# A change to a kernel

A Trainium2 kernel in Tile for eight cores. Each change is traced through the code before it is run; then its result is given, and at the end why.

## The inputs

From the reference program:

~~~python
kernel_name = 'mk_prb_d1_jaxref_r4_e0f608'
~~~

The reference program's inputs, by name, type and shape, before any split over the cores:

~~~text
L0_attn_x: bfloat16 [2, 2048, 512]
L0_attn_qkv_w: bfloat16 [1536, 512]
L0_attn_qkv_norm_w: bfloat16 [512]
L0_attn_proj_w: bfloat16 [512, 512]
L0_attn_proj_norm_w: bfloat16 [512]
L0_attn_norm_w: bfloat16 [512]
L0_attn_s: bfloat16 [16]
L0_ffn_w_gate: bfloat16 [512, 8]
L0_ffn_w_gate_up: bfloat16 [8, 512, 512]
L0_ffn_w_down: bfloat16 [8, 256, 512]
L0_ffn_w_sh_gate_up: bfloat16 [512, 2048]
L0_ffn_w_sh_down: bfloat16 [1024, 512]
~~~

## The kernel

This version passes the check below. Parts that the changes do not touch are left out, as marked.

~~~python
import numpy as np
from concourse import mybir, bass
from concourse.libnrt import ArmIdentity
from concourse.kernels.custom_comms.operand import get_peer_info
BF = mybir.dt.bfloat16
F32 = mybir.dt.float32
U32 = mybir.dt.uint32
U16 = mybir.dt.uint16
A = mybir.AluOpType
AF = mybir.ActivationFunctionType
X = mybir.AxisListType.X
ET = mybir.EngineType
C0, C1, C2 = 128, 64, 320
CAP = 8 * (C0 + C1)
EPS32 = float(np.finfo(np.float32).eps)
# ... lines 16 to 18 left out
def kernel(tc, ins, outs):
# ... lines 20 to 23 left out
    V, S, P, T = nc.vector, nc.scalar, nc.gpsimd, nc.tensor
# ... lines 25 to 32 left out
    with contextlib.ExitStack() as es:
        cp = es.enter_context(tc.sbuf_pool(name="const", bufs=1))
        wk = es.enter_context(tc.sbuf_pool(name="work", bufs=2))
        ps = es.enter_context(tc.psum_pool(name="ps", bufs=8))
        def bank(dt=F32, cols=512):
            t = ps.tile([128, cols], dt, name="pb")
            return t
        xt = [cp.tile([128, 512], BF, name=f"x{i}") for i in range(4)]
        for i in range(4):
            (nc.sync if i % 2 == 0 else nc.scalar).dma_start(out=xt[i][:], in_=x[0, i * 128:(i + 1) * 128, :])
        wg = cp.tile([128, 4, 8], BF, name="wg")
        nc.scalar.dma_start(out=wg[:], in_=ins["L0_ffn_w_gate"].rearrange("(k p) e -> p k e", p=128))
        sbf = cp.tile([128, 16], BF, name="sbf")
        nc.scalar.dma_start(out=sbf[:], in_=ins["L0_attn_s"][None, :].to_broadcast([128, 16]))
        wsg = [cp.tile([128, 2, 4, 512], BF, name=f"wsg{i}", tag=f"ev{i}") for i in range(2)]
        shg = ins["L0_ffn_w_sh_gate_up"].rearrange("(k p) f -> p k f", p=128)
        qn = cp.tile([128, 12, 512], BF, name="qn", tag="ev2")
        pn = cp.tile([128, 4, 512], BF, name="pn", tag="s2")
# ... lines 51 to 60 stand in the diff
        nc.sync.dma_start(out=ptab[:], in_=tabd[bass.ds(pid, 1), :].to_broadcast([128, 16]))
        nrm = cp.tile([128, 3, 4], BF, name="nrm")
        for n, key in enumerate(("L0_attn_qkv_norm_w", "L0_attn_norm_w", "L0_attn_proj_norm_w")):
            nc.sync.dma_start(out=nrm[:, n, :], in_=ins[key].rearrange("(k p) -> p k", p=128),
                                allow_slow_non_contiguous=True)
        nc.sync.dma_start(out=pn[:], in_=ins["L0_attn_proj_w"].rearrange("(o p) i -> p o i", p=128))
        xg = tc.dram_tile([4096, 512], BF, name="xg")
        eo = tc.dram_tile([4096, 512], BF, name="eo")
        zero = cp.tile([128, 512], BF, name="zero", tag="s3")
        V.memset(zero[:], 0.0)
        nc.sync.dma_start(out=xg[0:CAP, :].rearrange("(n p) c -> p n c", p=128),
                          in_=zero[:].unsqueeze(1).to_broadcast([128, CAP // 128, 512]))
# ... lines 73 to 75 left out
        wsd = cp.tile([128, 8, 512], BF, name="wsd")
        for e in range(8):
            nc.sync.dma_start(out=weg[e], in_=ins["L0_ffn_w_gate_up"][e].rearrange("(k p) f -> p k f", p=128))
        for e in range(8):
            nc.sync.dma_start(out=wed[e][:], in_=ins["L0_ffn_w_down"][e].rearrange("(k p) f -> p k f", p=128))
        nc.sync.dma_start(out=wsd[:], in_=ins["L0_ffn_w_sh_down"].rearrange("(k p) f -> p k f", p=128))
        ones_b = cp.tile([128, 128], BF, name="ones_b")
        V.memset(ones_b[:], 1.0)
# ... lines 84 to 89 stand in the diff
        P.iota(diff[:], pattern=[[1, 128]], base=0, channel_multiplier=-1, allow_small_or_imprecise_dtypes=True)
        iota8 = cp.tile([128, 8], F32, name="iota8")
        P.iota(iota8[:], pattern=[[1, 8]], base=0, channel_multiplier=0, allow_small_or_imprecise_dtypes=True)
        iota_t = cp.tile([128, 128], F32, name="iota_t")
        P.iota(iota_t[:], pattern=[[1, 128]], base=0, channel_multiplier=0, allow_small_or_imprecise_dtypes=True)
        rev = cp.tile([128, 1], F32, name="rev")
        P.iota(rev[:], pattern=[[0, 1]], base=128, channel_multiplier=-1, allow_small_or_imprecise_dtypes=True)
        utri = cp.tile([128, 128], BF, name="utri")
        P.affine_select(out=utri[:], in_=ones_b[:], pattern=[[1, 128]], compare_op=A.is_gt,
# ... lines 99 to 113 stand in the diff
        xn = cp.tile([128, 4, 512], BF, name="xn", tag="xn")
        for i in range(4):
            pt = bank(BF, 512)
            for k in range(4):
                T.transpose(pt[:, k * 128:(k + 1) * 128], xt[i][:, k * 128:(k + 1) * 128], ident[:])
            S.copy(out=xT[:, :, i * 128:(i + 1) * 128], in_=pt[:].rearrange("p (k t) -> p k t", k=4))
        for i in range(4):
            V.tensor_scalar(out=xn[:, i, :], in0=xt[i][:], scalar1=rstd[:, i:i + 1], scalar2=nmr[:, i:i + 1],
                            op0=A.mult, op1=A.add)
            pt = bank(BF, 512)
            for k in range(4):
                T.transpose(pt[:, k * 128:(k + 1) * 128], xn[:, i, k * 128:(k + 1) * 128], ident[:])
            V.tensor_copy(out=xnT[:, :, i * 128:(i + 1) * 128], in_=pt[:].rearrange("p (k t) -> p k t", k=4))
        pr = bank()
        for i in range(4):
            for k in range(4):
                T.matmul(pr[:, i * 8:(i + 1) * 8], lhsT=xT[:, k, i * 128:(i + 1) * 128], rhs=wg[:, k, :],
                         start=(k == 0), stop=(k == 3))
        prc = bank()
        for k in range(4):
            T.matmul(prc[:, 0:8], lhsT=ones_b[:], rhs=wg[:, k, :], start=(k == 0), stop=(k == 3))
        wgs = cp.tile([128, 8], F32, name="wgs")
        S.copy(out=wgs[:], in_=prc[:, 0:8])
        lg = cp.tile([128, 4, 8], F32, name="lg")
        mx = cp.tile([128, 4, 8], F32, name="mx")
        mi = cp.tile([128, 4, 8], U32, name="mi")
        mif = cp.tile([128, 4, 2], F32, name="mif")
        for i in range(4):
            t1 = wk.tile([128, 8], F32, name="t1")
            V.tensor_scalar(out=t1[:], in0=wgs[:], scalar1=nmr[:, i:i + 1], scalar2=None, op0=A.mult)
            V.scalar_tensor_tensor(out=lg[:, i, :], in0=pr[:, i * 8:(i + 1) * 8], scalar=rstd[:, i:i + 1],
# ... lines 145 to 150 stand in the diff
        sel = cp.tile([128, 4, 8], BF, name="sel")
        V.tensor_tensor(out=sel[:], in0=oh[:, :, 0, :], in1=oh[:, :, 1, :], op=A.add)
        selc = cp.tile([128, 5, 8], BF, name="selc")
        V.memset(selc[:, 0, :], 0.0)
        for i in range(4):
            V.tensor_tensor(out=selc[:, i + 1, :], in0=selc[:, i, :], in1=sel[:, i, :], op=A.add)
        prk = bank()
        T.matmul(prk[:, 0:32], lhsT=utri[:], rhs=sel[:].rearrange("p i e -> p (i e)"), start=True, stop=False)
        T.matmul(prk[:, 0:32], lhsT=ones_b[:], rhs=selc[:, 0:4, :].rearrange("p i e -> p (i e)"), start=False, stop=True)
        T.matmul(prk[:, 32:40], lhsT=ones_b[:], rhs=selc[:, 4, :], start=True, stop=True)
        steps = cp.tile([128, 3, 8], F32, name="steps")
        V.tensor_scalar(out=steps[:, 0, :], in0=iota8[:], scalar1=float(C0), scalar2=None, op0=A.mult)
        V.tensor_scalar(out=steps[:, 1, :], in0=iota8[:], scalar1=float(C1 - C0), scalar2=float(8 * C0 - C0), op0=A.mult, op1=A.add)
        V.tensor_scalar(out=steps[:, 2, :], in0=iota8[:], scalar1=float(C2 - C1), scalar2=float(8 * C1 - C1), op0=A.mult, op1=A.add)
# ... lines 165 to 167 left out
        def stp(n):
            return steps[:, n, :].unsqueeze(1).to_broadcast([128, 4, 8])
        V.tensor_tensor(out=rk[:], in0=rv, in1=stp(0), op=A.add)
        V.scalar_tensor_tensor(out=rr[:], in0=rv, scalar=float(C0), in1=stp(1), op0=A.is_ge, op1=A.mult)
        V.tensor_tensor(out=rk[:], in0=rk[:], in1=rr[:], op=A.add)
        V.scalar_tensor_tensor(out=rr[:], in0=rv, scalar=float(C0 + C1), in1=stp(2), op0=A.is_ge, op1=A.mult)
        V.tensor_tensor(out=rk[:], in0=rk[:], in1=rr[:], op=A.add)
        V.tensor_tensor(out=oh[:], in0=oh[:], in1=rk[:].unsqueeze(2).to_broadcast([128, 4, 2, 8]), op=A.mult)
        posf = cp.tile([128, 4, 2], F32, name="posf")
        V.tensor_reduce(out=posf[:], in_=oh[:], axis=X, op=A.add)
        pos = cp.tile([128, 8], U32, name="pos")
        V.tensor_copy(out=pos[:], in_=posf[:].rearrange("p i n -> p (i n)"))
        posc = cp.tile([128, 8], U32, name="posc")
        V.tensor_scalar(out=posc[:], in0=posf[:].rearrange("p i n -> p (i n)"), scalar1=float(CAP - 1), scalar2=None, op0=A.min)
        cmax = cp.tile([128, 1], F32, name="cmax")
        V.tensor_reduce(out=cmax[:], in_=prk[:, 32:40], axis=X, op=A.max)
        ovf = cp.tile([128, 1], U32, name="ovf")
        V.tensor_scalar(out=ovf[:], in0=cmax[:], scalar1=float(C0 + C1), scalar2=None, op0=A.is_gt)
        scat = []
        for i in range(4):
            for n in range(2):
                b = P.indirect_dma_start(out=xg[:, :], out_offset=bass.IndirectOffsetOnAxis(ap=pos[:, 2 * i + n:2 * i + n + 1], axis=0),
                                         in_=xn[:, i, :], in_offset=None)
# ... lines 191 to 229 stand in the diff
        S.activation(out=th[:], in_=dl[:], func=AF.Tanh, scale=0.5)
        w12 = cp.tile([128, 2, 4], F32, name="w12")
        P.tensor_scalar(out=w12[:, 0, :], in0=th[:], scalar1=0.5, scalar2=0.5, op0=A.mult, op1=A.add)
        P.tensor_scalar(out=w12[:, 1, :], in0=th[:], scalar1=-0.5, scalar2=0.5, op0=A.mult, op1=A.add)
        nrmf = cp.tile([128, 3, 4], F32, name="nrmf")
        P.tensor_copy(out=nrmf[:], in_=nrm[:])
        npw = cp.tile([128, 4], F32, name="npw")
        P.tensor_tensor(out=npw[:], in0=nrmf[:, 1, :], in1=nrmf[:, 2, :], op=A.mult)
        nrm2 = cp.tile([128, 4, 2], BF, name="nrm2")
        P.memset(nrm2[:], 1.0)
        P.tensor_tensor(out=nrm2[:, :, 1], in0=nrmf[:, 1, :], in1=nrmf[:, 1, :], op=A.mult)
        for k in range(4):
            V.tensor_scalar(out=hT[:, k, :], in0=xnT[:, k, :], scalar1=nrmf[:, 0, k:k + 1], scalar2=None, op0=A.mult)
        csq = cp.tile([128, 4], F32, name="csq")
        V.tensor_tensor(out=csq[:], in0=rstd[:], in1=rstd[:], op=A.mult)
# ... lines 245 to 300 stand in the diff
        kl = cp.tile([128, 4, 512], BF, name="kl", tag="s3")
        for g in range(4):
            pq = bank()
            for k in range(4):
                T.matmul(pq[:], lhsT=qT_w[:, k, 512 + g * 128:512 + (g + 1) * 128], rhs=hT[:, k, :],
                         start=(k == 0), stop=(k == 3))
            S.copy(out=kT[:, g, :], in_=pq[:])
        for i in range(4):
            pv = bank()
            for k in range(4):
                T.matmul(pv[:], lhsT=hT[:, k, i * 128:(i + 1) * 128], rhs=qT_w[:, k, 1024:1536],
                         start=(k == 0), stop=(k == 3))
            S.activation(out=vn[:, i, :], in_=pv[:], func=AF.Copy, scale=csq[:, i:i + 1])
        Lst = cp.tile([128, 5, 4, 32], F32, name="Lst")
        P.memset(Lst[:, 0, :, :], 0.0)
        for i in range(4):
            pt = bank(BF, 512)
            for g in range(4):
                T.transpose(pt[:, g * 128:(g + 1) * 128], kT[:, g, i * 128:(i + 1) * 128], ident[:])
# ... lines 320 to 325 stand in the diff
                         rhs=vn[:, i, g * 128:(g + 1) * 128], start=True, stop=True)
            tmp = wk.tile([128, 4, 32], F32, name="tmp")
            V.tensor_tensor(out=tmp[:], in0=Lst[:, i, :, :], in1=lamn(1).unsqueeze(2).to_broadcast([128, 4, 32]), op=A.mult)
            for j in range(4):
                sl = slice(32 * j, 32 * j + 32)
                V.tensor_tensor(out=Lst[sl, i + 1, :, :], in0=tmp[sl, :, :],
                                in1=pk[sl, :].rearrange("p (g c) -> p g c", g=4)[:, :, 32 * j:32 * j + 32], op=A.add)
        Fst = cp.tile([128, 128], F32, name="Fst")
        V.tensor_copy(out=Fst[:], in_=Lst[:, 4, :, :].rearrange("p g e -> p (g e)"))
        Sall = cp.tile([128, 8, 128], F32, name="Sall")
        inv = {ArmIdentity(k, n=128).logical: ArmIdentity(k, n=128).pa for k in range(128)}
# ... lines 337 to 352 stand in the diff
            return b
        stores = []
        def expert_pair(p):
            xm = wk.tile([128, 2, 512], BF, name="xm")
            xo = wk.tile([128, 512], BF, name="xo")
            after_scatter(nc.sync.dma_start(out=xm[:], in_=xg[2 * p * C0:(2 * p + 2) * C0, :].rearrange("(e s) c -> s e c", e=2)))
            after_scatter(nc.sync.dma_start(out=xo[:], in_=xg[8 * C0 + 2 * p * C1:8 * C0 + (2 * p + 2) * C1, :]))
            xgT = wk.tile([128, 4, 2, C0 + C1], BF, name="xgT")
            pt = bank(BF, 1024)
            for k in range(4):
                for e in range(2):
                    T.transpose(pt[:, (2 * k + e) * 128:(2 * k + e + 1) * 128], xm[:, e, k * 128:(k + 1) * 128], ident[:])
            S.copy(out=xgT[:, :, :, 0:C0], in_=pt[:].rearrange("p (k e s) -> p k e s", k=4, e=2))
            pt = bank(BF, 512)
            for k in range(4):
                T.transpose(pt[:, k * 128:(k + 1) * 128], xo[:, k * 128:(k + 1) * 128], ident[:])
            V.tensor_copy(out=xgT[:, :, :, C0:C0 + C1], in_=pt[:].rearrange("p (k e s) -> p k e s", k=4, e=2))
            act = wk.tile([128, 2, 2, C0 + C1], BF, name="act")
            for e in range(2):
                pg, pu = bank(), bank()
                for f in range(2):
                    for k in range(4):
                        T.matmul(pg[:, f * 192:(f + 1) * 192], lhsT=weg[2 * p + e][:, k, f * 128:(f + 1) * 128],
                                 rhs=xgT[:, k, e, :], start=(k == 0), stop=(k == 3))
                for f in range(2):
                    for k in range(4):
                        T.matmul(pu[:, f * 192:(f + 1) * 192], lhsT=weg[2 * p + e][:, k, 256 + f * 128:256 + (f + 1) * 128],
                                 rhs=xgT[:, k, e, :], start=(k == 0), stop=(k == 3))
                sg = wk.tile([128, 2, 192], BF, name="sge")
                S.activation(out=sg[:], in_=pg[:, 0:384].rearrange("p (f s) -> p f s", f=2), func=AF.Silu)
                V.tensor_tensor(out=act[:, e, :, :], in0=sg[:], in1=pu[:, 0:384].rearrange("p (f s) -> p f s", f=2), op=A.mult)
            em = wk.tile([128, 2, 512], BF, name="em")
            for e in range(2):
                po = bank()
                for f in range(2):
                    T.matmul(po[:], lhsT=act[:, e, f, 0:C0], rhs=wed[2 * p + e][:, f, :], start=(f == 0), stop=(f == 1))
                if e == 0:
                    S.copy(out=em[:, e, :], in_=po[:])
                else:
                    V.tensor_copy(out=em[:, e, :], in_=po[:])
            stores.append(nc.sync.dma_start(out=eo[2 * p * C0:(2 * p + 2) * C0, :].rearrange("(e s) c -> s e c", e=2), in_=em[:]))
            po = bank()
            for e in range(2):
                for f in range(2):
                    T.matmul(po[64 * e:64 * e + 64, :], lhsT=act[:, e, f, C0:C0 + C1], rhs=wed[2 * p + e][:, f, :],
                             start=(f == 0), stop=(f == 1), skip_group_check=True)
            eov = wk.tile([128, 512], BF, name="eov", bufs=1)
            S.copy(out=eov[:], in_=po[:])
            stores.append(nc.sync.dma_start(out=eo[8 * C0 + 2 * p * C1:8 * C0 + (2 * p + 2) * C1, :], in_=eov[:]))
        Sin = cp.tile([128, 4, 32], F32, name="Sin")
        oTw = cp.tile([128, 4, 512], BF, name="oTw", tag="s1")
        osq = cp.tile([128, 4, 512], BF, name="osq", tag="s2")
        sbds = [cp.tile([128, 4, 128], BF, name=f"sbd{i}") for i in range(2)]
        for t in sbds:
            P.memset(t[:], 0.0)
        def attn_in():
            sm = cp.tile([128, 8, 4, 32], F32, name="sm", tag="s3")
            V.tensor_tensor(out=sm[:], in0=Sall[:].rearrange("p r (g e) -> p r g e", g=4),
# ... lines 411 to 424 stand in the diff
                for j in range(4):
                    sl = slice(32 * j, 32 * j + 32)
                    T.matmul(pbs[j][:, g * 128:(g + 1) * 128], lhsT=kT[sl, g, tk], rhs=qT[sl, g, tk],
# ... lines 428 to 435 stand in the diff
                         start=(g == 0), stop=False, skip_group_check=True)
            for g in range(4):
                for j in range(4):
                    h = 4 * g + j
                    T.matmul(po[32 * j:32 * j + 32, g * 128:(g + 1) * 128], lhsT=vn[:, i, h * 32:(h + 1) * 32],
                             rhs=pts[j][:, g, :], start=False, stop=(g == 3), skip_group_check=True)
# ... lines 442 to 509 stand in the diff
                ca = wk.tile([128, 4], F32, name="ca", bufs=1)
                for n, c in ((0, cb), (1, ca)):
                    V.tensor_scalar(out=c[:], in0=mif[:, :, n], scalar1=float(e), scalar2=None, op0=A.is_equal)
                    V.tensor_tensor(out=c[:], in0=c[:], in1=w12[:, n, :], op=A.mult)
                V.tensor_tensor(out=cb[:], in0=cb[:], in1=ca[:], op=A.add)
# ... lines 515 to 546 stand in the diff
                peer = get_peer_info(arm.pa, dst)
                cc.remote_dma(every[i][:, r, :], fin, remote_sem=cc.sems[i], pid=peer.peer_pid,
                              routing_id=peer.peer_routing_id, dma_engine_mask=peer.peer_dma_mask)
                if r == 0:
                    tot = sum(bin(get_peer_info(inv[arm.logical + q], dst).peer_dma_mask).count("1") for q in range(8))
                    cc.wait_inc(cc.sems[i], tot, acquire=[every[i][:]])
                    nc.sync.dma_start(out=arms_out[i], in_=every[i][:])
~~~

## The check

Each version is built for the chip and then run in the instruction-level simulator with its race detector on. The run must end, and the outputs must be finite and agree with the reference within bounds. A version can fail by a data race, a semaphore race, a deadlock, NaN or inf, wrong values, a read of memory that it has not written, or a refusal by the build. The simulator fills memory that was never written with NaN and refuses most reads of bytes that still belong to an earlier tile. Tile gives a tile its slot at its first write; tiles of one tag take their slots in the order in which the code first writes them, while other ready work may be reordered; a deadlock over slots is found when the kernel is built. The race detector takes semaphore waits and drains, with what follows from them, as order. Queue order serves between TensorE's matmuls and transposes, except in the row-tile case below; on another engine it does not order a compute instruction's write after an earlier compute instruction's read, whatever the distance. It also counts as data races, when nothing orders them, two engines on one PSUM bank and 32-partition quadrant, reads included; two matmuls from different row tiles of one tiling mode into one bank and quadrant; and two Pool instructions in which different Q7 cores both read or both write the same 16 partitions, the cores being counted from each operand's start partition. A wait on an engine's compute instruction covers its earlier compute instructions. Most reads of SBUF or PSUM bytes last written under another tensor's name are refused, padding included.

## Change 1, to the kernel above

~~~diff
--- before.py
+++ after.py
@@ -51,10 +51,10 @@
         qv = ins["L0_attn_qkv_w"].rearrange("(o p) i -> p o i", p=128)
         def ld_wsg(i):
             nc.sync.dma_start(out=wsg[i % 2][:, i // 2], in_=shg[:, :, i * 512:(i + 1) * 512])
+        for h in (1, 2, 0):
+            nc.sync.dma_start(out=qn[:, h * 4:(h + 1) * 4, :], in_=qv[:, h * 4:(h + 1) * 4, :])
         ld_wsg(0)
         ld_wsg(2)
-        for h in range(2):
-            nc.sync.dma_start(out=qn[:, h * 6:(h + 1) * 6, :], in_=qv[:, h * 6:(h + 1) * 6, :])
         ld_wsg(1)
         ld_wsg(3)
         ptab = cp.tile([128, 16], F32, name="ptab")
@@ -84,6 +84,8 @@
         ident = cp.tile([128, 128], BF, name="ident")
         P.affine_select(out=ident[:], in_=ones_b[:], pattern=[[-1, 128]], compare_op=A.is_equal,
                         fill=0.0, base=0, channel_multiplier=1)
+        ones_f = cp.tile([128, 128], F32, name="ones_f")
+        V.memset(ones_f[:], 1.0)
         neghalf = cp.tile([128, 4], F32, name="neghalf")
         V.memset(neghalf[:], -0.5)
         diff = cp.tile([128, 128], F32, name="diff")
@@ -99,15 +101,17 @@
                         fill=0.0, base=0, channel_multiplier=-1)
         st = cp.tile([128, 4, 6], F32, name="st")
         mv = cp.tile([128, 4, 2], F32, name="mv")
-        for i in range(4):
-            V.bn_stats(out=st[:, i, :], in_=xt[i][:])
-            V.bn_aggr(out=mv[:, i, :], in_=st[:, i, :])
         ve = cp.tile([128, 4], F32, name="ve")
-        V.tensor_scalar(out=ve[:], in0=mv[:, :, 1], scalar1=1e-5, scalar2=None, op0=A.add)
         rstd = cp.tile([128, 4], F32, name="rstd")
-        P.tensor_tensor(out=rstd[:], in0=ve[:], in1=neghalf[:], op=A.pow)
         nmr = cp.tile([128, 4], F32, name="nmr")
-        V.scalar_tensor_tensor(out=nmr[:], in0=mv[:, :, 0], scalar=-1.0, in1=rstd[:], op0=A.mult, op1=A.mult)
+        for h in range(2):
+            sl = slice(2 * h, 2 * h + 2)
+            for i in (2 * h, 2 * h + 1):
+                V.bn_stats(out=st[:, i, :], in_=xt[i][:])
+                V.bn_aggr(out=mv[:, i, :], in_=st[:, i, :])
+            V.tensor_scalar(out=ve[:, sl], in0=mv[:, sl, 1], scalar1=1e-5, scalar2=None, op0=A.add)
+            P.tensor_tensor(out=rstd[:, sl], in0=ve[:, sl], in1=neghalf[:, sl], op=A.pow)
+            V.scalar_tensor_tensor(out=nmr[:, sl], in0=mv[:, sl, 0], scalar=-1.0, in1=rstd[:, sl], op0=A.mult, op1=A.mult)
         xT = cp.tile([128, 4, 512], BF, name="xT", tag="s1")
         xh = cp.tile([128, 2, 4, 512], BF, name="xh", tag="xh")
         xnT, hT = xh[:, 0], xh[:, 1]
@@ -145,6 +149,90 @@
                                    in1=t1[:], op0=A.mult, op1=A.add)
             V.max_with_indices(out_max=mx[:, i, :], out_indices=mi[:, i, :], in_=lg[:, i, :])
         V.tensor_copy(out=mif[:], in_=mi[:, :, 0:2])
+        wm = cp.tile([128, 2], F32, name="wm")
+        thr = cp.tile([128, 4], F32, name="thr")
+        qT_w = cp.tile([128, 4, 1536], BF, name="qT_w", tag="qT_w")
+        pT_w = cp.tile([128, 4, 512], BF, name="pT_w", tag="xn")
+        asum = cp.tile([128, 8], F32, name="asum")
+        def quant_in(src, no, dst, col, order, on_v):
+            for m, o in enumerate(order):
+                sl = src[:, o:o + 2, :].rearrange("p o i -> p (o i)")
+                pt = bank(BF, 1024)
+                for k in range(4):
+                    for oo in range(2):
+                        T.transpose(pt[:, (k * 2 + oo) * 128:(k * 2 + oo + 1) * 128], src[:, o + oo, k * 128:(k + 1) * 128], ident[:])
+                ptv = pt[:].rearrange("p (k c) -> p k c", k=4)
+                if m in on_v:
+                    S.copy(out=dst[:, :, o * 128:(o + 2) * 128], in_=ptv)
+                    V.tensor_reduce(out=asum[:, col + m:col + m + 1], in_=sl, axis=X, op=A.add, apply_absolute_value=True)
+                else:
+                    V.tensor_copy(out=dst[:, :, o * 128:(o + 2) * 128], in_=ptv)
+                    scr = wk.tile([128, 1024], BF, name="tb", bufs=1)
+                    S.activation(out=scr[:], in_=sl, func=AF.Abs, accum_out=asum[:, col + m:col + m + 1])
+        def quant_mean(n, no, col):
+            asm = cp.tile([128, 1], F32, name=f"asm{n}")
+            V.tensor_reduce(out=asm[:], in_=asum[:, col:col + no // 2], axis=X, op=A.add)
+            pm = bank()
+            T.matmul(pm[:, 0:1], lhsT=ones_f[:], rhs=asm[:], start=True, stop=True)
+            V.tensor_scalar(out=wm[:, n:n + 1], in0=pm[:, 0:1], scalar1=1.0 / (no * 65536), scalar2=1e-5,
+                            op0=A.mult, op1=A.max)
+            for m in range(2):
+                V.tensor_scalar(out=thr[:, 2 * n + m:2 * n + m + 1], in0=wm[:, n:n + 1], scalar1=0.5 - m, scalar2=None, op0=A.mult)
+        def quant_out(n, dst, cs):
+            for c in cs:
+                sl = dst[:, :, c:c + 256]
+                ta = wk.tile([128, 4, 256], BF, name="ta")
+                tb = wk.tile([128, 4, 256], BF, name="tb", bufs=1)
+                V.tensor_scalar(out=ta[:], in0=sl, scalar1=thr[:, 2 * n:2 * n + 1], scalar2=None, op0=A.is_gt)
+                V.tensor_scalar(out=tb[:], in0=sl, scalar1=thr[:, 2 * n + 1:2 * n + 2], scalar2=None, op0=A.is_lt)
+                V.tensor_tensor(out=sl, in0=ta[:], in1=tb[:], op=A.subtract)
+        quant_in(qn, 12, qT_w, 0, (4, 6, 8, 10, 0, 2), (0, 3))
+        nsb = cp.tile([128, 16], F32, name="nsb")
+        P.tensor_scalar(out=nsb[:], in0=sbf[:], scalar1=-1.0, scalar2=None, op0=A.mult)
+        nsp = cp.tile([128, 4], F32, name="nsp")
+        for j in range(4):
+            P.tensor_copy(out=nsp[32 * j:32 * j + 32, :], in_=nsb[32 * j:32 * j + 32, j:16:4])
+        dcl = cp.tile([128, 128], F32, name="dcl")
+        P.tensor_scalar(out=dcl[:], in0=diff[:], scalar1=0.0, scalar2=None, op0=A.max)
+        mask = cp.tile([128, 4, 4, 128], BF, name="mask")
+        marg = cp.tile([128, 4, 4, 128], F32, name="marg", tag="acts")
+        for j in range(4):
+            P.tensor_tensor(out=marg[:, j, :, :], in0=dcl[:].unsqueeze(1).to_broadcast([128, 4, 128]),
+                            in1=nsb[:, j:16:4].unsqueeze(2).to_broadcast([128, 4, 128]), op=A.mult)
+        S.activation(out=mask[:], in_=marg[:], func=AF.Exp)
+        for j in range(4):
+            P.affine_select(out=mask[:, j, :, :], in_=mask[:, j, :, :], pattern=[[0, 4], [1, 128]],
+                            compare_op=A.is_ge, fill=0.0, base=0, channel_multiplier=-1)
+        lamt = cp.tile([128, 4, 128], BF, name="lamt")
+        for g in range(4):
+            S.activation(out=lamt[:, g, :], in_=iota_t[:], func=AF.Exp, scale=nsp[:, g:g + 1])
+        earg = cp.tile([128, 64], F32, name="earg")
+        P.tensor_scalar(out=earg[:, 0:16], in0=nsb[:], scalar1=rev[:, 0:1], scalar2=None, op0=A.mult)
+        for n in range(4):
+            P.tensor_scalar(out=earg[:, 16 + 4 * n:20 + 4 * n], in0=nsp[:], scalar1=128.0 * n, scalar2=None, op0=A.mult)
+        P.tensor_tensor(out=earg[:, 32:64].rearrange("p (r g) -> p r g", g=4),
+                        in0=ptab[:, 0:8].unsqueeze(2).to_broadcast([128, 8, 4]),
+                        in1=nsp[:].unsqueeze(1).to_broadcast([128, 8, 4]), op=A.mult)
+        eexp = cp.tile([128, 64], F32, name="eexp")
+        S.activation(out=eexp[:], in_=earg[:], func=AF.Exp)
+        coef = cp.tile([128, 8, 4], F32, name="coef")
+        P.tensor_tensor(out=coef[:], in0=eexp[:, 32:64].rearrange("p (r g) -> p r g", g=4),
+                        in1=ptab[:, 8:16].unsqueeze(2).to_broadcast([128, 8, 4]), op=A.mult)
+        lrev = eexp[:, 0:16]
+        def lamn(n):
+            return eexp[:, 16 + 4 * n:20 + 4 * n]
+        acts = cp.tile([128, 8, 512], BF, name="acts", tag="acts")
+        def shared_gu(f):
+            b, c = divmod(f, 4)
+            pg, pu = bank(), bank()
+            for k in range(4):
+                T.matmul(pg[:], lhsT=wsg[b][:, 0, k, c * 128:(c + 1) * 128], rhs=xnT[:, k, :], start=(k == 0), stop=(k == 3))
+            for k in range(4):
+                T.matmul(pu[:], lhsT=wsg[b][:, 1, k, c * 128:(c + 1) * 128], rhs=xnT[:, k, :], start=(k == 0), stop=(k == 3))
+            sg = wk.tile([128, 512], BF, name="sg")
+            S.activation(out=sg[:], in_=pg[:], func=AF.Silu)
+            V.tensor_tensor(out=acts[:, f, :], in0=sg[:], in1=pu[:], op=A.mult)
+        shared_gu(0)
         oh = cp.tile([128, 4, 2, 8], F32, name="oh")
         V.tensor_tensor(out=oh[:], in0=mif[:].unsqueeze(3).to_broadcast([128, 4, 2, 8]),
                         in1=iota8[:].unsqueeze(1).unsqueeze(1).to_broadcast([128, 4, 2, 8]), op=A.is_equal)
@@ -191,39 +279,8 @@
                 for o in scat:
                     tc.declare_no_dep(b.ins, o.ins, reason="rows of one dispatch are distinct")
                 scat.append(b)
-        nsb = cp.tile([128, 16], F32, name="nsb")
-        P.tensor_scalar(out=nsb[:], in0=sbf[:], scalar1=-1.0, scalar2=None, op0=A.mult)
-        nsp = cp.tile([128, 4], F32, name="nsp")
-        for j in range(4):
-            P.tensor_copy(out=nsp[32 * j:32 * j + 32, :], in_=nsb[32 * j:32 * j + 32, j:16:4])
-        dcl = cp.tile([128, 128], F32, name="dcl")
-        P.tensor_scalar(out=dcl[:], in0=diff[:], scalar1=0.0, scalar2=None, op0=A.max)
-        mask = cp.tile([128, 4, 4, 128], BF, name="mask")
-        for j in range(4):
-            for g in range(4):
-                h = 4 * g + j
-                S.activation(out=mask[:, j, g, :], in_=dcl[:], func=AF.Exp, scale=nsb[:, h:h + 1])
-        for j in range(4):
-            P.affine_select(out=mask[:, j, :, :], in_=mask[:, j, :, :], pattern=[[0, 4], [1, 128]],
-                            compare_op=A.is_ge, fill=0.0, base=0, channel_multiplier=-1)
-        lamt = cp.tile([128, 4, 128], BF, name="lamt")
-        for g in range(4):
-            S.activation(out=lamt[:, g, :], in_=iota_t[:], func=AF.Exp, scale=nsp[:, g:g + 1])
-        earg = cp.tile([128, 64], F32, name="earg")
-        P.tensor_scalar(out=earg[:, 0:16], in0=nsb[:], scalar1=rev[:, 0:1], scalar2=None, op0=A.mult)
-        for n in range(4):
-            P.tensor_scalar(out=earg[:, 16 + 4 * n:20 + 4 * n], in0=nsp[:], scalar1=128.0 * n, scalar2=None, op0=A.mult)
-        P.tensor_tensor(out=earg[:, 32:64].rearrange("p (r g) -> p r g", g=4),
-                        in0=ptab[:, 0:8].unsqueeze(2).to_broadcast([128, 8, 4]),
-                        in1=nsp[:].unsqueeze(1).to_broadcast([128, 8, 4]), op=A.mult)
-        eexp = cp.tile([128, 64], F32, name="eexp")
-        S.activation(out=eexp[:], in_=earg[:], func=AF.Exp)
-        coef = cp.tile([128, 8, 4], F32, name="coef")
-        P.tensor_tensor(out=coef[:], in0=eexp[:, 32:64].rearrange("p (r g) -> p r g", g=4),
-                        in1=ptab[:, 8:16].unsqueeze(2).to_broadcast([128, 8, 4]), op=A.mult)
-        lrev = eexp[:, 0:16]
-        def lamn(n):
-            return eexp[:, 16 + 4 * n:20 + 4 * n]
+        quant_mean(0, 12, 0)
+        shared_gu(1)
         dl = cp.tile([128, 4], F32, name="dl")
         V.tensor_tensor(out=dl[:], in0=mx[:, :, 0], in1=mx[:, :, 1], op=A.subtract)
         th = cp.tile([128, 4], F32, name="th")
@@ -245,56 +302,14 @@
         V.tensor_tensor(out=csq[:], in0=csq[:], in1=mv[:, :, 1], op=A.mult)
         V.tensor_scalar(out=csq[:], in0=csq[:], scalar1=EPS32, scalar2=None, op0=A.add)
         V.reciprocal(out=csq[:], in_=csq[:])
-        wm = cp.tile([128, 2], F32, name="wm")
-        thr = cp.tile([128, 4], F32, name="thr")
-        qT_w = cp.tile([128, 4, 1536], BF, name="qT_w", tag="qT_w")
-        pT_w = cp.tile([128, 4, 512], BF, name="pT_w", tag="xn")
-        def quant(src, n, no, dst):
-            pm = bank()
-            for o in range(0, no, 2):
-                ta = wk.tile([128, 1024], BF, name="ta", bufs=2)
-                V.tensor_scalar(out=ta[:].bitcast(U16), in0=src[:, o:o + 2, :].rearrange("p o i -> p (o i)").bitcast(U16),
-                                scalar1=0x7FFF, scalar2=None, op0=A.bitwise_and)
-                for oo in range(2):
-                    T.matmul(pm[:], lhsT=ones_b[:], rhs=ta[:, oo * 512:(oo + 1) * 512], start=(o + oo == 0),
-                             stop=(o + oo == no - 1))
-            V.tensor_reduce(out=wm[:, n:n + 1], in_=pm[:], axis=X, op=A.add)
-            V.tensor_scalar(out=wm[:, n:n + 1], in0=wm[:, n:n + 1], scalar1=1.0 / (no * 65536), scalar2=1e-5,
-                            op0=A.mult, op1=A.max)
-            for m in range(2):
-                V.tensor_scalar(out=thr[:, 2 * n + m:2 * n + m + 1], in0=wm[:, n:n + 1], scalar1=0.5 - m, scalar2=None, op0=A.mult)
-            order = list(range(4, no, 2)) + [0, 2] if no > 4 else [0, 2]
-            for o in order:
-                sl = src[:, o:o + 2, :].rearrange("p o i -> p (o i)")
-                ta = wk.tile([128, 1024], BF, name="ta", bufs=2)
-                tb = wk.tile([128, 1024], BF, name="tb", bufs=1)
-                V.tensor_scalar(out=ta[:], in0=sl, scalar1=thr[:, 2 * n:2 * n + 1], scalar2=None, op0=A.is_gt)
-                V.tensor_scalar(out=tb[:], in0=sl, scalar1=thr[:, 2 * n + 1:2 * n + 2], scalar2=None, op0=A.is_lt)
-                V.tensor_tensor(out=ta[:], in0=ta[:], in1=tb[:], op=A.subtract)
-                pt = bank(BF, 1024)
-                for k in range(4):
-                    for oo in range(2):
-                        T.transpose(pt[:, (k * 2 + oo) * 128:(k * 2 + oo + 1) * 128],
-                                    ta[:, oo * 512 + k * 128: oo * 512 + (k + 1) * 128], ident[:])
-                S.activation(out=dst[:, :, o * 128:(o + 2) * 128], in_=pt[:].rearrange("p (k c) -> p k c", k=4),
-                             func=AF.Copy)
-        acts = cp.tile([128, 8, 512], BF, name="acts")
-        def shared_gu(f):
-            b, c = divmod(f, 4)
-            pg, pu = bank(), bank()
-            for k in range(4):
-                T.matmul(pg[:], lhsT=wsg[b][:, 0, k, c * 128:(c + 1) * 128], rhs=xnT[:, k, :], start=(k == 0), stop=(k == 3))
-            for k in range(4):
-                T.matmul(pu[:], lhsT=wsg[b][:, 1, k, c * 128:(c + 1) * 128], rhs=xnT[:, k, :], start=(k == 0), stop=(k == 3))
-            sg = wk.tile([128, 512], BF, name="sg")
-            S.activation(out=sg[:], in_=pg[:], func=AF.Silu)
-            V.tensor_tensor(out=acts[:, f, :], in0=sg[:], in1=pu[:], op=A.mult)
-        for f in range(4):
-            shared_gu(f)
-        quant(qn, 0, 12, qT_w)
+        quant_out(0, qT_w, (512, 768, 1024, 1280, 0, 256))
+        shared_gu(2)
+        shared_gu(3)
+        quant_in(pn, 4, pT_w, 6, (0, 2), (1,))
+        quant_mean(1, 4, 6)
         for f in range(4, 8):
             shared_gu(f)
-        qT = cp.tile([128, 4, 512], BF, name="qT")
+        qT = cp.tile([128, 4, 512], BF, name="qT", tag="qT")
         qlT = cp.tile([128, 4, 512], BF, name="qlT")
         kT = cp.tile([128, 4, 512], BF, name="kT", tag="kT")
         vn = cp.tile([128, 4, 512], BF, name="vn")
@@ -320,6 +335,16 @@
             V.tensor_tensor(out=kl[:, i, :].rearrange("p (h d) -> p h d", d=32),
                             in0=pt[:].rearrange("p (h d) -> p h d", d=32),
                             in1=lrev.unsqueeze(2).to_broadcast([128, 16, 32]), op=A.mult)
+        for g in range(4):
+            pq = bank()
+            for k in range(4):
+                T.matmul(pq[:], lhsT=qT_w[:, k, g * 128:(g + 1) * 128], rhs=hT[:, k, :],
+                         start=(k == 0), stop=(k == 3))
+            S.copy(out=qT[:, g, :], in_=pq[:])
+            P.tensor_tensor(out=qlT[:, g, :].rearrange("p (c t) -> p c t", c=4),
+                            in0=qT[:, g, :].rearrange("p (c t) -> p c t", c=4),
+                            in1=lamt[:, g, :].unsqueeze(1).to_broadcast([128, 4, 128]), op=A.mult)
+        for i in range(4):
             pk = bank()
             for g in range(4):
                 T.matmul(pk[:, g * 128:(g + 1) * 128], lhsT=kl[:, i, g * 128:(g + 1) * 128],
@@ -337,16 +362,6 @@
         with tc.collective(replica_groups=[list(range(8))], shared_outs=[Sall[:]], sems=1) as cc:
             inc = cc.remote_dma_broadcast_einops(Sall[:], Fst[:], remote_sem=cc.sems[0], repeat="R p f -> S p R f")
             cc.wait_inc(cc.sems[0], inc, acquire=[Sall[:]])
-        for g in range(4):
-            pq = bank()
-            for k in range(4):
-                T.matmul(pq[:], lhsT=qT_w[:, k, g * 128:(g + 1) * 128], rhs=hT[:, k, :],
-                         start=(k == 0), stop=(k == 3))
-            S.copy(out=qT[:, g, :], in_=pq[:])
-            P.tensor_tensor(out=qlT[:, g, :].rearrange("p (c t) -> p c t", c=4),
-                            in0=qT[:, g, :].rearrange("p (c t) -> p c t", c=4),
-                            in1=lamt[:, g, :].unsqueeze(1).to_broadcast([128, 4, 128]), op=A.mult)
-        quant(pn, 1, 4, pT_w)
         def after_scatter(b):
             for o in scat:
                 tc.add_manual_dep(b.ins, o.ins.name, DEP, reason="dispatch rows")
@@ -411,14 +426,8 @@
                             in1=coef[:].unsqueeze(3).to_broadcast([128, 8, 4, 32]), op=A.mult)
             V.tensor_reduce(out=Sin[:].rearrange("p g e -> p (g e)"),
                             in_=sm[:].rearrange("p r g e -> p (g e) r"), axis=X, op=A.add)
-        def attn(i):
+        def scores(i):
             tk = slice(i * 128, (i + 1) * 128)
-            sbd = sbds[i % 2]
-            sx = wk.tile([128, 4, 32], F32, name="sx")
-            V.tensor_tensor(out=sx[:], in0=Sin[:], in1=lamn(i).unsqueeze(2).to_broadcast([128, 4, 32]), op=A.mult)
-            for j in range(4):
-                sl = slice(32 * j, 32 * j + 32)
-                V.tensor_tensor(out=sbd[sl, :, 32 * j:32 * j + 32], in0=sx[sl, :, :], in1=Lst[sl, i, :, :], op=A.add)
             pts = []
             pbs = [bank() for j in range(4)]
             for g in range(4):
@@ -428,8 +437,36 @@
                              start=True, stop=True)
             for j in range(4):
                 pp = wk.tile([128, 4, 128], BF, name=f"pp{j}", bufs=2)
-                V.tensor_tensor(out=pp[:], in0=pbs[j][:].rearrange("p (g t) -> p g t", g=4), in1=mask[:, j, :, :], op=A.mult)
+                pv = pbs[j][:].rearrange("p (g t) -> p g t", g=4)
+                if j >= 2:
+                    S.copy(out=pp[:], in_=pv)
+                    pv = pp[:]
+                V.tensor_tensor(out=pp[:], in0=pv, in1=mask[:, j, :, :], op=A.mult)
                 pts.append(pp)
+            return pts
+        m3 = cp.tile([128, 2], F32, name="m3")
+        kz = cp.tile([128, 1], F32, name="kz")
+        cz = cp.tile([128, 4], F32, name="cz")
+        asc = cp.tile([128, 4], F32, name="asc")
+        zz = cp.tile([128, 4], F32, name="zz")
+        def asc_const():
+            V.tensor_tensor(out=m3[:, 0:1], in0=wm[:, 0:1], in1=wm[:, 0:1], op=A.mult)
+            V.tensor_tensor(out=m3[:, 0:1], in0=m3[:, 0:1], in1=wm[:, 0:1], op=A.mult)
+            V.tensor_tensor(out=m3[:, 0:1], in0=m3[:, 0:1], in1=m3[:, 0:1], op=A.mult)
+            V.tensor_scalar(out=cz[:], in0=csq[:], scalar1=m3[:, 0:1], scalar2=1.0 / 32.0, op0=A.mult, op1=A.mult)
+            V.reciprocal(out=cz[:], in_=cz[:])
+            V.tensor_tensor(out=kz[:], in0=wm[:, 1:2], in1=wm[:, 1:2], op=A.mult)
+            V.reciprocal(out=kz[:], in_=kz[:])
+            V.tensor_scalar(out=cz[:], in0=cz[:], scalar1=1e-6 * EPS32, scalar2=kz[:, 0:1], op0=A.mult, op1=A.mult)
+            V.tensor_scalar(out=kz[:], in0=kz[:], scalar1=1.0 / 512, scalar2=None, op0=A.mult)
+        def attn(i, pts):
+            tk = slice(i * 128, (i + 1) * 128)
+            sbd = sbds[i % 2]
+            sx = wk.tile([128, 4, 32], F32, name="sx", bufs=1)
+            V.tensor_tensor(out=sx[:], in0=Sin[:], in1=lamn(i).unsqueeze(2).to_broadcast([128, 4, 32]), op=A.mult)
+            for j in range(4):
+                sl = slice(32 * j, 32 * j + 32)
+                V.tensor_tensor(out=sbd[sl, :, 32 * j:32 * j + 32], in0=sx[sl, :, :], in1=Lst[sl, i, :, :], op=A.add)
             po = bank()
             for g in range(4):
                 T.matmul(po[:, g * 128:(g + 1) * 128], lhsT=sbd[:, g, :], rhs=qlT[:, g, tk],
@@ -442,68 +479,58 @@
             S.activation(out=osq[:, :, tk], in_=po[:].rearrange("p (g t) -> p g t", g=4), func=AF.Square)
             V.tensor_tensor(out=oTw[:, :, tk], in0=po[:].rearrange("p (g t) -> p g t", g=4),
                             in1=npw[:].unsqueeze(2).to_broadcast([128, 4, 128]), op=A.mult)
+            pss = bank()
+            for g in range(4):
+                T.matmul(pss[:, 0:2], lhsT=osq[:, g, tk], rhs=nrm2[:, g, :], start=(g == 0), stop=(g == 3))
+            V.tensor_copy(out=zz[:, i:i + 1], in_=pss[:, 1:2])
+            V.scalar_tensor_tensor(out=zz[:, i:i + 1], in0=pss[:, 0:1], scalar=EPS32, in1=zz[:, i:i + 1], op0=A.mult, op1=A.add)
+            V.tensor_scalar(out=zz[:, i:i + 1], in0=zz[:, i:i + 1], scalar1=kz[:, 0:1], scalar2=cz[:, i:i + 1],
+                            op0=A.mult, op1=A.add)
+            P.tensor_tensor(out=asc[:, i:i + 1], in0=zz[:, i:i + 1], in1=neghalf[:, 0:1], op=A.pow)
+        def shared_down(i):
+            pf = bank()
+            for f in range(8):
+                T.matmul(pf[:], lhsT=acts[:, f, i * 128:(i + 1) * 128], rhs=wsd[:, f, :], start=(f == 0), stop=(f == 7))
+            return pf
+        quant_out(1, pT_w, (0, 256))
+        asc_const()
         expert_pair(0)
+        expert_pair(1)
         attn_in()
-        attn(0)
-        attn(1)
-        expert_pair(1)
-        attn(2)
-        attn(3)
+        pts = {0: scores(0)}
         expert_pair(2)
+        pts[1] = scores(1)
         expert_pair(3)
-        pss = bank()
-        for i in range(4):
-            for g in range(4):
-                T.matmul(pss[:, i * 2:i * 2 + 2], lhsT=osq[:, g, i * 128:(i + 1) * 128], rhs=nrm2[:, g, :],
-                         start=(g == 0), stop=(g == 3))
-        pssv = pss[:, 0:8].rearrange("p (i n) -> p i n", n=2)
-        g2 = cp.tile([128, 4], F32, name="g2")
-        m3 = cp.tile([128, 2], F32, name="m3")
-        V.tensor_tensor(out=m3[:, 0:1], in0=wm[:, 0:1], in1=wm[:, 0:1], op=A.mult)
-        V.tensor_tensor(out=m3[:, 0:1], in0=m3[:, 0:1], in1=wm[:, 0:1], op=A.mult)
-        V.tensor_tensor(out=m3[:, 1:2], in0=m3[:, 0:1], in1=m3[:, 0:1], op=A.mult)
-        V.tensor_scalar(out=g2[:], in0=csq[:], scalar1=m3[:, 1:2], scalar2=1.0 / 32.0, op0=A.mult, op1=A.mult)
-        q1 = cp.tile([128, 4], F32, name="q1")
-        V.scalar_tensor_tensor(out=q1[:], in0=pssv[:, :, 0], scalar=1.0 / 512, in1=g2[:], op0=A.mult, op1=A.mult)
-        V.tensor_scalar(out=q1[:], in0=q1[:], scalar1=1e-6, scalar2=None, op0=A.add)
-        V.reciprocal(out=q1[:], in_=q1[:])
-        V.tensor_tensor(out=q1[:], in0=q1[:], in1=g2[:], op=A.mult)
-        q2 = cp.tile([128, 4], F32, name="q2")
-        V.scalar_tensor_tensor(out=q2[:], in0=pssv[:, :, 1], scalar=1.0 / 512, in1=q1[:], op0=A.mult, op1=A.mult)
-        V.tensor_scalar(out=q2[:], in0=q2[:], scalar1=EPS32, scalar2=None, op0=A.add)
-        V.reciprocal(out=q2[:], in_=q2[:])
-        V.tensor_tensor(out=q2[:], in0=q2[:], in1=q1[:], op=A.mult)
-        poshalf = cp.tile([128, 4], F32, name="poshalf")
-        P.memset(poshalf[:], 0.5)
-        asc = cp.tile([128, 4], F32, name="asc")
-        P.tensor_tensor(out=asc[:], in0=q2[:], in1=poshalf[:], op=A.pow)
-        V.tensor_scalar(out=asc[:], in0=asc[:], scalar1=wm[:, 1:2], scalar2=None, op0=A.mult)
         arms_out = out.rearrange("b n c -> (b n) c").rearrange("(r i p) c -> i p r c", r=8, p=128)
         every = [cp.tile([128, 8, 512], BF, name=f"every{i}", tag=("ev0", "ev1", "ev2", "wp1")[i]) for i in range(4)]
         cc = es.enter_context(tc.collective(replica_groups=[list(range(8))],
                                             shared_outs=[e[:] for e in every], sems=4))
         gtt = cp.tile([128, 8, 512], BF, name="gtt", tag="xh")
         acct = cp.tile([128, 4, 512], F32, name="acct", tag="wp0")
-        fint = cp.tile([128, 4, 512], BF, name="fint", tag="kT")
-        accs = []
+        fint = cp.tile([128, 4, 512], BF, name="fint", tag="wp2")
         for i in range(4):
             acc = acct[:, i, :]
             for n in range(2):
                 P.indirect_dma_start(out=gtt[:, 2 * i + n, :], out_offset=None, in_=eo[:, :],
                                      in_offset=bass.IndirectOffsetOnAxis(ap=posc[:, 2 * i + n:2 * i + n + 1], axis=0))
+        attn(0, pts[0])
+        pfs = {0: shared_down(0)}
+        attn(1, pts[1])
+        for i in range(4):
+            acc = acct[:, i, :]
+            for n in range(2):
                 V.scalar_tensor_tensor(out=acc, in0=gtt[:, 2 * i + n, :], scalar=w12[:, n, i:i + 1],
                                        in1=xt[i][:] if n == 0 else acc, op0=A.mult, op1=A.add)
-            accs.append(acc)
         rov = nc.values_load(ovf[0:1, 0:1], min_val=0, max_val=1)
         with tc.If(rov > 0):
+            fp0, fp1 = bank(), bank()
             fb = cp.tile([128, 12, 512], BF, name="fb", tag="qT_w")
             for i in range(4):
                 V.tensor_scalar(out=fb[:, 10, :], in0=xt[i][:], scalar1=rstd[:, i:i + 1], scalar2=nmr[:, i:i + 1],
                                 op0=A.mult, op1=A.add)
-                pt = bank(BF, 512)
                 for k in range(4):
-                    T.transpose(pt[:, k * 128:(k + 1) * 128], fb[:, 10, k * 128:(k + 1) * 128], ident[:])
-                V.tensor_copy(out=fb[:, 0:4, i * 128:(i + 1) * 128], in_=pt[:].rearrange("p (k t) -> p k t", k=4))
+                    T.transpose(fp0[:, 0:256].bitcast(BF)[:, k * 128:(k + 1) * 128], fb[:, 10, k * 128:(k + 1) * 128], ident[:])
+                V.tensor_copy(out=fb[:, 0:4, i * 128:(i + 1) * 128], in_=fp0[:, 0:256].bitcast(BF).rearrange("p (k t) -> p k t", k=4))
                 V.tensor_copy(out=acct[:, i, :], in_=xt[i][:])
             for e in range(8):
                 cb = wk.tile([128, 4], F32, name="cb", bufs=1)
@@ -515,32 +542,30 @@
                 nc.sync.dma_start(out=fb[:, 4:8, :], in_=ins["L0_ffn_w_gate_up"][e].rearrange("(k p) f -> p k f", p=128))
                 nc.sync.dma_start(out=fb[:, 8:10, :], in_=ins["L0_ffn_w_down"][e].rearrange("(k p) f -> p k f", p=128))
                 for f in range(2):
-                    pg, pu = bank(), bank()
                     for k in range(4):
-                        T.matmul(pg[:], lhsT=fb[:, 4 + k, f * 128:(f + 1) * 128], rhs=fb[:, k, :], start=(k == 0), stop=(k == 3))
+                        T.matmul(fp0[:], lhsT=fb[:, 4 + k, f * 128:(f + 1) * 128], rhs=fb[:, k, :], start=(k == 0), stop=(k == 3))
                     for k in range(4):
-                        T.matmul(pu[:], lhsT=fb[:, 4 + k, 256 + f * 128:256 + (f + 1) * 128], rhs=fb[:, k, :],
+                        T.matmul(fp1[:], lhsT=fb[:, 4 + k, 256 + f * 128:256 + (f + 1) * 128], rhs=fb[:, k, :],
                                  start=(k == 0), stop=(k == 3))
-                    S.activation(out=fb[:, 10 + f, :], in_=pg[:], func=AF.Silu)
-                    V.tensor_tensor(out=fb[:, 10 + f, :], in0=fb[:, 10 + f, :], in1=pu[:], op=A.mult)
+                    S.activation(out=fb[:, 10 + f, :], in_=fp0[:], func=AF.Silu)
+                    V.tensor_tensor(out=fb[:, 10 + f, :], in0=fb[:, 10 + f, :], in1=fp1[:], op=A.mult)
                 for i in range(4):
-                    po = bank()
                     for f in range(2):
-                        T.matmul(po[:], lhsT=fb[:, 10 + f, i * 128:(i + 1) * 128], rhs=fb[:, 8 + f, :],
+                        T.matmul(fp0[:], lhsT=fb[:, 10 + f, i * 128:(i + 1) * 128], rhs=fb[:, 8 + f, :],
                                  start=(f == 0), stop=(f == 1))
-                    V.scalar_tensor_tensor(out=acct[:, i, :], in0=po[:], scalar=cb[:, i:i + 1], in1=acct[:, i, :],
+                    V.scalar_tensor_tensor(out=acct[:, i, :], in0=fp0[:], scalar=cb[:, i:i + 1], in1=acct[:, i, :],
                                            op0=A.mult, op1=A.add)
         for i in range(4):
             tk = slice(i * 128, (i + 1) * 128)
-            pf = bank()
-            for f in range(8):
-                T.matmul(pf[:], lhsT=acts[:, f, tk], rhs=wsd[:, f, :], start=(f == 0), stop=(f == 7))
+            if i >= 2:
+                attn(i, scores(i))
+            pf = pfs[i] if i in pfs else shared_down(i)
             pj = bank()
             for g in range(4):
                 T.matmul(pj[:], lhsT=oTw[:, g, tk], rhs=pT_w[:, g, :], start=(g == 0), stop=(g == 3))
-            V.tensor_tensor(out=accs[i], in0=accs[i], in1=pf[:], op=A.add)
             fin = fint[:, i, :]
-            V.scalar_tensor_tensor(out=fin, in0=pj[:], scalar=asc[:, i:i + 1], in1=accs[i], op0=A.mult, op1=A.add)
+            V.scalar_tensor_tensor(out=acct[:, i, :], in0=pj[:], scalar=asc[:, i:i + 1], in1=acct[:, i, :], op0=A.mult, op1=A.add)
+            V.tensor_tensor(out=fin, in0=acct[:, i, :], in1=pf[:], op=A.add)
             for arm in tc.SwitchCoreId([ET.Pool, ET.SP], n=128):
                 r = arm.logical % 8
                 dst = inv[arm.logical - r]
~~~

### Trace

1. Hunks in order.
 - Loads: `qn` now arrives in three DMAs, `h` in (1, 2, 0), ahead of `ld_wsg`.
 - `ones_f` (512 B) is added.
 - The statistics are computed in two halves of `ve`, `rstd` and `nmr`.
 - `quant` becomes `quant_in`, `quant_mean` and `quant_out`. `scr` uses tag `tb`, and `marg` shares tag `acts` with `acts`.
 - The mask and decay constants move ahead of routing. `shared_gu` calls are spread out.
 - q projections move ahead of the state loop, and the `kl` loop is split from the `pk` loop.
 - `attn` splits into `scores` and `attn`, and the `asc` algebra is redone per block.
 - `fint` moves to tag `wp2`.
 - The `If` body reuses `fp0` and `fp1`.
 - The final loop runs blocks 2 and 3 of attention.

2. Loads. Slices h=1, 2, 0 cover rows 4–7, 8–11 and 0–3 of `qn`, all 12. `quant_in` takes o = 4, 6, 8, 10, 0, 2, so every pair lies inside one slice.

3. Statistics. For h=0, `sl` is 0:2 and `bn_aggr` writes `mv[:, 0:2]` first; h=1 does 2:4. Each `rstd` column is written before the xn loop reads it.

4. `quant_in` shapes. `pt` is 1024 bf16, which is 2048 bytes, one bank. Transpose (k, oo) lands at column (2k+oo)·128, and `"p (k c) -> p k c"` gives c = oo·128+t, so `dst[:, :, o*128:(o+2)*128]` gets the right transpose. Six pairs fill 1536 columns, and two fill the 512 of `pT_w`. Both PSUM readers are ScalarE or VectorE, and the absolute sum reads SBUF `src`.

5. Is the mean still right? Columns 0–5 of `asum` are each written once (m=0, 3 by VectorE, the others by `accum_out`); columns 6 and 7 belong to `pn`. The fp32 sum over partitions by `ones_f` divides by 12·65536 = 786432 = 1536·512, and for pn 4·65536 = 512·512. `asm`, `ones_f` and the accumulators are all F32, so no low-precision accumulation appears.

6. `quant_out` compares the raw transposed weights with ±wm/2 and stores is_gt minus is_lt in place. Columns 512, 768, 1024, 1280, 0, 256 cover `qT_w`, and this precedes the k, v and q matmuls in the code. For `pT_w`, (0, 256) precedes the `pj` matmuls. Thresholding a transposed copy gives the same ternary values.

7. Tags. `marg` is 4·4·128·4 = 8192 bytes; `acts` is 8·512·2 = 8192. `marg` is first written earlier in the code and its sole reader is `S.activation(out=mask[:], in_=marg[:]`, traced before `shared_gu(0)` writes `acts`. `pT_w` takes the slot of `xn` after the scatters, which depend only on work traced earlier. `scr` and `tb` are both 2048 bytes with `bufs=1`, and each is dead after its own pair. `fint` in `wp2` depends on the left-out declaration of those tags; `acct` and `every3` use wp0 and wp1 in the same way, and `fint` is first written after `expert_pair(3)`. No backward dependency is visible.

8. Pool reads of `nsb`. The copies `in_=nsb[32 * j:32 * j + 32, j:16:4]` are counted from partition 32j, so for j=1 core 0 reads partitions 32–47. Later `marg` reads all of `nsb`, with core 2 on partitions 32–47. Formerly the next whole read, `earg`, came after `affine_select`, behind a ScalarE round trip from `dcl`. Is that order lost? The first `marg` also reads `dcl`, a Pool write traced after the four copies. Tile adds a wait for this read-after-write on `dcl`; that wait covers earlier Pool work, copies included. If the scheduler put `dcl` ahead of the copies, that cover would shrink, because `dcl` needs only `diff`. This stays a residual risk, not a shown fault.

9. Mask values. `marg[:, j, g, t]` is dcl·(−s[4g+j]), exactly the old argument with scale `nsb[:, h]`. `affine_select` still clears the negative side. `ptab`, `iota_t`, `rev` and `lamn` are defined before their moved uses.

10. State loop. The `kl` loop fills all four blocks, then q is projected, then `pk` for i=0..3 reads `kl[:, i]` and `vn`. Each bank is evacuated in its own trip. `Lst[:, i+1]` still follows `Lst[:, i]`.

11. `scores`. Row tile j writes only `pbs[j]`, its own bank, which meets the PSUM page's row-tile rule. For j≥2 `S.copy` fills `pp` and VectorE multiplies in place. The `pp{j}` tags have two slots: scores(0) and scores(1) fill both, and attn(0) and attn(1) consume them before scores(2) is written.

12. Banks late on. Order: `po` and `pss` of attn(0), `pf0`, `po` and `pss` of attn(1), `fp0` and `fp1`, then `pj`. Only `pf0` stays held, 1 of 8, until the i=0 addition. For i=2, four score banks, `po`, `pss`, `pf` and `pj` come in sequence, each score bank being freed by its copy or multiply. No cycle of slots forms.

13. `asc`. `m3[:, 0]` goes wm², wm³, wm⁶. With g2 = csq·wm⁶/32, `cz` becomes 1e-6·EPS/(g2·wm1²) and `kz` 1/(512·wm1²). The old form gives 1/asc² = (s1/512 + EPS·(s0/512 + 1e-6/g2))/wm1². The new `zz` = (s1 + EPS·s0)·kz + cz is identical, then the power −0.5. VectorE takes one PSUM input per instruction here: `pss[:, 1:2]` is copied first, then `pss[:, 0:1]` is combined with SBUF `zz`.

14. `If` body. `fp0[:, 0:256].bitcast(BF)` is 512 bf16 columns, 1024 bytes. Transposes, `V.tensor_copy` and the later matmuls share the tile, and its dependencies serialize them. Matmuls into `fp0` begin with `start` at k=0 and f=0.

15. Final loop. After the i=0 arm, core r=0 may wait in `cc.wait_inc` before its Pool power for block 2. That wait needs only block-0 sends of all cores, none of which needs a later result from core 0. So the wait ends. The sum acct + asc·pj + pf only regroups additions, and `fin` is written before the arm reads it.

16. Space. The printed growth is `ones_f` and some small columns, while several small tiles and one `sx` slot go. The whole total cannot be formed.

17. Weighing. Arithmetic, coverage, tags and banks all close. The riskiest new access is the whole-partition Pool read of `nsb` in `marg`; the `dcl` operand of that instruction, written by Pool after the copies in the code, closes it if the schedule keeps that order. The unseen schedule keeps some doubt; a pass is the likelier forecast, and a data race there is the next candidate.

Verdict before the run: it passes the check (chance of passing: 66 in 100).

### Result

The version passed the check.

## Why change 1 passed

A near version deadlocked:

~~~text
concourse.bass_interp.DeadlockException: Deadlock detected!
Tile pb_1403 (needed by I-1400, BassTileConditionalBlock from kernel.py::525) is waiting for a slot of tag 'pb' (without tag= or offset=, a tile's tag is its name) of pool 'ps' (bufs=8); only 1 of that tag's slots is held (by pb_1331), but this control-flow block can't start until as many are free as its body uses.
If the tiles on a line above must be live at the same time, raise bufs= for their tag or give some of them another tag.
Core 0, ins I-1827, InstMatmult from kernel.py::567 deadlocked waiting for instruction I-1823, InstMatmult from kernel.py::556 to start in instruction I-1827
[cut]
~~~

From that version to this one:

~~~diff
--- before.py
+++ after.py
@@ -524,12 +524,12 @@
         rov = nc.values_load(ovf[0:1, 0:1], min_val=0, max_val=1)
         with tc.If(rov > 0):
+            fp0, fp1 = bank(), bank()
             fb = cp.tile([128, 12, 512], BF, name="fb", tag="qT_w")
             for i in range(4):
                 V.tensor_scalar(out=fb[:, 10, :], in0=xt[i][:], scalar1=rstd[:, i:i + 1], scalar2=nmr[:, i:i + 1],
                                 op0=A.mult, op1=A.add)
-                pt = bank(BF, 512)
                 for k in range(4):
-                    T.transpose(pt[:, k * 128:(k + 1) * 128], fb[:, 10, k * 128:(k + 1) * 128], ident[:])
-                V.tensor_copy(out=fb[:, 0:4, i * 128:(i + 1) * 128], in_=pt[:].rearrange("p (k t) -> p k t", k=4))
+                    T.transpose(fp0[:, 0:256].bitcast(BF)[:, k * 128:(k + 1) * 128], fb[:, 10, k * 128:(k + 1) * 128], ident[:])
+                V.tensor_copy(out=fb[:, 0:4, i * 128:(i + 1) * 128], in_=fp0[:, 0:256].bitcast(BF).rearrange("p (k t) -> p k t", k=4))
                 V.tensor_copy(out=acct[:, i, :], in_=xt[i][:])
             for e in range(8):
@@ -543,18 +543,16 @@
                 nc.sync.dma_start(out=fb[:, 8:10, :], in_=ins["L0_ffn_w_down"][e].rearrange("(k p) f -> p k f", p=128))
                 for f in range(2):
-                    pg, pu = bank(), bank()
                     for k in range(4):
-                        T.matmul(pg[:], lhsT=fb[:, 4 + k, f * 128:(f + 1) * 128], rhs=fb[:, k, :], start=(k == 0), stop=(k == 3))
+                        T.matmul(fp0[:], lhsT=fb[:, 4 + k, f * 128:(f + 1) * 128], rhs=fb[:, k, :], start=(k == 0), stop=(k == 3))
                     for k in range(4):
-                        T.matmul(pu[:], lhsT=fb[:, 4 + k, 256 + f * 128:256 + (f + 1) * 128], rhs=fb[:, k, :],
+                        T.matmul(fp1[:], lhsT=fb[:, 4 + k, 256 + f * 128:256 + (f + 1) * 128], rhs=fb[:, k, :],
                                  start=(k == 0), stop=(k == 3))
-                    S.activation(out=fb[:, 10 + f, :], in_=pg[:], func=AF.Silu)
-                    V.tensor_tensor(out=fb[:, 10 + f, :], in0=fb[:, 10 + f, :], in1=pu[:], op=A.mult)
+                    S.activation(out=fb[:, 10 + f, :], in_=fp0[:], func=AF.Silu)
+                    V.tensor_tensor(out=fb[:, 10 + f, :], in0=fb[:, 10 + f, :], in1=fp1[:], op=A.mult)
                 for i in range(4):
-                    po = bank()
                     for f in range(2):
-                        T.matmul(po[:], lhsT=fb[:, 10 + f, i * 128:(i + 1) * 128], rhs=fb[:, 8 + f, :],
+                        T.matmul(fp0[:], lhsT=fb[:, 10 + f, i * 128:(i + 1) * 128], rhs=fb[:, 8 + f, :],
                                  start=(f == 0), stop=(f == 1))
-                    V.scalar_tensor_tensor(out=acct[:, i, :], in0=po[:], scalar=cb[:, i:i + 1], in1=acct[:, i, :],
+                    V.scalar_tensor_tensor(out=acct[:, i, :], in0=fp0[:], scalar=cb[:, i:i + 1], in1=acct[:, i, :],
                                            op0=A.mult, op1=A.add)
         for i in range(4):
~~~

The place most likely to break is the conditional block `with tc.If(rov > 0):`, because one PSUM bank now stays live across it. `pfs = {0: shared_down(0)}` fills a `pb` tile before the block, and its reader, `V.tensor_tensor(out=fin, in0=acct[:, i, :], in1=pf[:], op=A.add)`, stands after it.

The deciding rule comes from the message: a control-flow block "can't start until as many are free as its body uses". The pool has `bufs=8`. The near version's body called `bank()` for `pt`, `pg`, `pu` and `po`: 4 + 8·(4 + 4) = 68 tiles cycling through the tag. With one slot held, seven free ones did not suffice, so the body asked for all 8. The holder pb_1331 must be `pfs[0]`: every other bank filled before the block also has its last reader before it. Its release follows the block, and the block waits for its release.

`fp0, fp1 = bank(), bank()` cuts the need to two slots. With one held, seven remain, so the block can start. Reuse of `fp0` for transposes, gate matmuls and down matmuls is ordered by tile dependencies: a ScalarE or VectorE read stands between each use and the next, and the next write waits for it.

The kernel before the change had the greedy body too. It was protected because `pf = bank()` came only after the block, and `pss` was consumed by `q1` and `q2` before it.

On a chip. No chip run of this version is shown, and a pass in the simulator leaves that open.

The trace in hindsight. Step 12 decided it: it counts `pf0` as the one bank held and the body's banks as `fp0` and `fp1`. It does not state that the block needs all its body's slots free before it starts, so the real risk is closed only by the count, and step 17 names a different access as the riskiest.

Step 15 is false in "may wait in `cc.wait_inc`": by default that call executes nothing and holds no engine; later accesses to `every[i]`, such as the `arms_out` DMA, wait for the count. Its conclusion stands.

Step 7 rests on left-out tag declarations for `wp2`, and step 16 forms no total; the pass settles both for the build. Step 8's doubt is settled for the simulated schedule only; another schedule is not run.

To carry over. When a change keeps a PSUM tile live across a `tc.If`, count the slots of that tag the body uses and check that they and the held tile fit together in `bufs`, since the block needs them free before it starts.
